# A change to a kernel

A Trainium2 kernel in raw Bass. Each change is traced through the code before it is run; then its result is given, and at the end why.

## The inputs

From the reference program:

~~~python
kernel_name = 'mk_cond_seq_d4_seqx_r4_a05c5b'
~~~

The reference program's inputs, by name, type and shape:

~~~text
x: float32 [4, 512, 512]
cond_2048: float32 [4, 512]
pos_BxS: int32 [4, 512]
mask_1x1xSxS_ff0: float32 [1, 1, 512, 512]
L0_cond_W_ada: float32 [1024, 512]
L0_cond_b_ada: float32 [1024]
L0_cond_Wq: float32 [512, 512]
L0_cond_Wkd: float32 [128, 512]
L0_cond_Wku: float32 [128, 128]
L0_cond_Wvu: float32 [128, 128]
L0_cond_Wo: float32 [512, 512]
L1_cond_ln1_w: float32 [512]
L1_cond_ln1_tw: float32 [512, 512]
L1_cond_ln2_w: float32 [512]
L1_cond_ln2_tw: float32 [512, 512]
L1_cond_Wq: float32 [512, 512]
L1_cond_Wk: float32 [64, 512]
L1_cond_Wv: float32 [64, 512]
L1_cond_Wo: float32 [512, 512]
L1_cond_Wg: float32 [2048, 512]
L1_cond_Wu: float32 [2048, 512]
L1_cond_Wd: float32 [512, 2048]
L2_cond_Wqkv: float32 [1536, 512]
L2_cond_q_bias: float32 [512]
L2_cond_v_bias: float32 [512]
L2_cond_scale_mul_log: float32 [1, 16, 1, 1]
L2_cond_Wproj: float32 [512, 512]
L2_cond_bproj: float32 [512]
L2_cond_Wada: float32 [3072, 512]
L2_cond_bada: float32 [3072]
L2_cond_Wfc1: float32 [2048, 512]
L2_cond_bfc1: float32 [2048]
L2_cond_Wfc2: float32 [512, 2048]
L2_cond_bfc2: float32 [512]
L3_cond_W1: float32 [8, 64, 256]
L3_cond_b1: float32 [8, 256]
L3_cond_W2: float32 [8, 256, 64]
L3_cond_b2: float32 [8, 64]
L3_cond_emb_W: float32 [512, 1024]
L3_cond_emb_b: float32 [1024]
L3_cond_ln_g: float32 [512]
L3_cond_ln_b: float32 [512]
L3_cond_out_W: float32 [512, 512]
L3_cond_out_b: float32 [512]
~~~

## The kernel

This version passes the check below. Parts that the changes do not touch are left out, as marked.

~~~python
from contextlib import ExitStack
import numpy as np
# ... lines 3 to 8 stand in the diff
AX_X = mybir.AxisListType.X
P = 128
B, T, D = 4, 512, 512
C = D // P
TT = T // P
HID = 2048
HC = 256
NCH = HID // HC
# ... lines 17 to 19 left out
class Step:
    n = {}
    def pe(self, k, e, b, at): pass
    def act(self, k, e, b, at): pass
    def dve(self, k, e, b, at): pass
    def pool(self, k, e, b, at): pass
def start_wait(k, e, at, *names):
    for name in names:
# ... lines 28 to 38 stand in the diff
        start_wait(k, e, at, "act", "dve", "pool")
        if not s.rms:
            for c in range(C):
                mm = e.matmul(k.bank(0), k.ones[:], s.src(b, c), start=c == 0, stop=c == C - 1)
            mm.then_inc(k.done["pe"], 1)
        for c in range(C):
            e.wait_ge(k.done["act"], at["act"] + c + 1)
            mm = e.matmul(k.bank(1), k.ones[:], k.t1[:, c, :], start=c == 0, stop=c == C - 1)
# ... lines 47 to 67 stand in the diff
            if not s.rms:
                e.wait_ge(k.done["dve"], at["dve"] + c + 1)
            e.activation(k.t1[:, c, :], s.centred(k, b, c), ACT.Square).then_inc(k.done["act"], 1)
        e.wait_ge(k.done["pe"], at["pe"] + s.n["pe"])
        e.activation(k.sd[:], k.bank(1), ACT.Sqrt, bias=s.eps, scale=1.0)\
            .then_inc(k.done["act"], 1)
# ... lines 74 to 85 stand in the diff
    def __init__(s, groups, mats, put_act, put_dve, width=T, only=None, load=None):
        s.groups, s.mats, s.put_act, s.put_dve, s.width, s.only = groups, mats, put_act, put_dve, width, only
        s.load = load
        to_act = [s.by(g) == "act" for g in range(groups)]
        s.n = {"pe": groups, "act": sum(to_act), "dve": groups - sum(to_act)}
# ... lines 91 to 94 left out
    def pe(s, k, e, b, at):
        start_wait(k, e, at, "act", "dve", "pool")
        if s.load is not None:
            e.wait_ge(*s.load)
        for g in range(s.groups):
# ... lines 100 to 102 left out
            mats = s.mats(b, g)
            for i, (lhsT, rhs) in enumerate(mats):
                mm = e.matmul(k.bank(g % 4)[:, 0:s.width], lhsT, rhs,
                              start=i == 0, stop=i == len(mats) - 1)
            mm.then_inc(k.done["pe"], 1)
    def act(s, k, e, b, at):
        if s.n["act"]:
            start_wait(k, e, at, "act", "dve", "pe", "pool")
        for g in range(s.groups):
            if s.by(g) == "act":
                e.wait_ge(k.done["pe"], at["pe"] + g + 1)
                s.put_act(e, b, g, k.bank(g % 4)[:, 0:s.width]).then_inc(k.done["act"], 1)
    def dve(s, k, e, b, at):
        if s.n["dve"]:
            start_wait(k, e, at, "act", "dve", "pe", "pool")
        for g in range(s.groups):
            if s.by(g) == "dve":
                e.wait_ge(k.done["pe"], at["pe"] + g + 1)
                s.put_dve(e, b, g, k.bank(g % 4)[:, 0:s.width]).then_inc(k.done["dve"], 1)
class Rope(Step):
    def __init__(s, tiles, perm, cos, sin):
        s.tiles, s.perm, s.cos, s.sin = tiles, perm, cos, sin
        s.n = {"pe": len(tiles), "dve": 2 * len(tiles), "pool": len(tiles)}
    def pe(s, k, e, b, at):
        start_wait(k, e, at, "act", "dve", "pool")
        for g, z in enumerate(s.tiles):
            if g >= 4:
                e.wait_ge(k.done["dve"], at["dve"] + g - 3)
            e.matmul(k.bank(g % 4), s.perm, z, start=True, stop=True).then_inc(k.done["pe"], 1)
    def dve(s, k, e, b, at):
        start_wait(k, e, at, "act", "dve", "pe", "pool")
        for g in range(len(s.tiles)):
            e.wait_ge(k.done["pe"], at["pe"] + g + 1)
            e.tensor_tensor(k.ropet[:, g, :], k.bank(g % 4), s.sin, ALU.mult).then_inc(k.done["dve"], 1)
        for g, z in enumerate(s.tiles):
            e.wait_ge(k.done["dve"], at["dve"] + g + 1)
            e.wait_ge(k.done["pool"], at["pool"] + g + 1)
            e.tensor_tensor(z, z, k.ropet[:, g, :], ALU.add).then_inc(k.done["dve"], 1)
    def pool(s, k, e, b, at):
        start_wait(k, e, at, "act", "dve", "pe", "pool")
        for g, z in enumerate(s.tiles):
            e.wait_ge(k.done["pe"], at["pe"] + g + 1)
            e.tensor_tensor(z, z, s.cos, ALU.mult).then_inc(k.done["pool"], 1)
class Angles(Step):
# ... lines 147 to 152 left out
    def dve(s, k, e, b, at):
        start_wait(k, e, at, "act", "dve", "pe", "pool")
        done = [0]
        def inc(ins):
            done[0] += 1
            ins.then_inc(k.done["dve"], 1)
# ... lines 159 to 163 left out
        for src, parts, out in ((ang, (s.C1, s.C2, s.C3), k.sint), (r, (s.C1, s.C2), k.cost)):
            inc(e.tensor_scalar(kk, src, 1 / (2 * np.pi), s.MAGIC, ALU.mult, ALU.add))
            inc(e.tensor_scalar(kk, kk, s.MAGIC, None, ALU.subtract))
            for part in parts:
                inc(e.scalar_tensor_tensor(out=r, in0=kk, scalar=-part, in1=src, op0=ALU.mult, op1=ALU.add))
                src = r
# ... lines 170 to 173 left out
    def act(s, k, e, b, at):
        start_wait(k, e, at, "act", "dve", "pe", "pool")
        e.wait_ge(k.done["dve"], at["dve"] + s.n["dve"])
        e.activation(k.sinr[:], k.sint, ACT.Sin).then_inc(k.done["act"], 1)
        e.activation(k.cosr[:], k.cost, ACT.Sin).then_inc(k.done["act"], 1)
class Sign(Step):
    n = {"dve": 1}
    def dve(s, k, e, b, at):
        start_wait(k, e, at, "act", "dve", "pe", "pool")
        e.tensor_scalar(k.sinr[:], k.sinr[:], k.sign[:, 0:1], None, ALU.mult).then_inc(k.done["dve"], 1)
class QKNorm(Step):
# ... lines 185 to 197 left out
    def act(s, k, e, b, at):
        start_wait(k, e, at, "act", "dve", "pe", "pool")
        for g in range(2 * C + 1):
            if g < 2 * C:
                if g >= 4:
                    e.wait_ge(k.done["pe"], at["pe"] + g - 3)
                e.activation(k.t1[:, g % 4, :], s.tile(k, g), ACT.Square).then_inc(k.done["act"], 1)
            if g >= 1:
# ... lines 206 to 209 left out
                e.activation(k.ropet[:, f % 4, :], k.bank(f % 4), ACT.Sqrt).then_inc(k.done["act"], 1)
    def dve(s, k, e, b, at):
        start_wait(k, e, at, "act", "dve", "pe", "pool")
        for g in range(2 * C):
# ... lines 214 to 220 left out
            scale = k.smul[:, g:g + 1] if g < C else 1.0
            e.scalar_tensor_tensor(out=z, in0=z, scalar=scale, in1=r, op0=ALU.mult, op1=ALU.mult)\
                .then_inc(k.done["dve"], 1)
class Attention(Step):
    def __init__(s, H, q_of, k_of, v_of, dv, bias_loaded, tiles_of):
        s.bias_loaded, biased = bias_loaded, bias_loaded is not None
        s.H, s.q_of, s.k_of, s.v_of, s.dv, s.biased, s.tiles_of = H, q_of, k_of, v_of, dv, biased, tiles_of
        s.U = TT * H
        s.pe_order, s.act_order, s.dve_order = [], [], []
        for t in range(s.U + 8):
            if t < s.U:
                s.pe_order.append(("scores", t))
                s.dve_order.append(("max", t))
                s.act_order.append(("exp", t))
            if 0 <= t - 2 < s.U:
                s.pe_order.append(("turn", t - 2))
                (s.act_order if t % 2 == 0 else s.dve_order).append(("copy", t - 2))
            if 0 <= t - 3 < s.U:
                s.pe_order.append(("values", t - 3))
            if t >= 4 and (t - 4) % H == H - 1 and t - 4 < s.U:
                s.dve_order += [("recip", (t - 4) // H), ("norm", (t - 4) // H)]
            if t >= 6 and (t - 6) % H == H - 1 and t - 6 < s.U:
                s.pe_order.append(("outturn", (t - 6) // H))
                s.act_order.append(("outcopy", (t - 6) // H))
        s.i = {}
        for name, order in (("pe", s.pe_order), ("act", s.act_order), ("dve", s.dve_order)):
            for n, op in enumerate(order):
                s.i[op] = (name, n + 1)
        s.n = {"pe": len(s.pe_order), "act": len(s.act_order), "dve": len(s.dve_order)}
    def wait(s, k, e, at, kind, index):
        name, n = s.i[(kind, index)]
        e.wait_ge(k.done[name], at[name] + n)
    def S(s, k, u):
# ... lines 254 to 256 left out
    def pe(s, k, e, b, at):
        start_wait(k, e, at, "act", "dve", "pool")
        for kind, u in s.pe_order:
            if kind == "scores":
                if u >= 3:
                    s.wait(k, e, at, "max" if s.biased else "exp", u - 3)
                i, h = u // s.H, u % s.H
                mm = e.matmul(s.S(k, u), s.q_of(h, i), s.k_of(h, s.tiles_of(i)), start=True, stop=True)
            elif kind == "turn":
                s.wait(k, e, at, "exp", u)
                if u >= 2:
                    s.wait(k, e, at, "copy", u - 2)
                for j in range(s.tiles_of(u // s.H)):
                    mm = e.transpose(k.bank(3 + u % 2)[:, j * P:(j + 1) * P],
                                     k.Pb[:, u % 3, j * P:(j + 1) * P], k.ident[:])
            elif kind == "values":
                i, h = u // s.H, u % s.H
                s.wait(k, e, at, "copy", u)
                if h == 0 and i >= 2:
                    s.wait(k, e, at, "norm", i - 2)
                n = s.tiles_of(i)
                for j in range(n):
                    mm = e.matmul(s.O(k, i)[:, h * s.dv:(h + 1) * s.dv],
                                  k.PT[:, u % 3, j * P:(j + 1) * P], s.v_of(h, j),
                                  start=j == 0, stop=j == n - 1)
            else:
                s.wait(k, e, at, "norm", u)
                if u >= 1:
                    s.wait(k, e, at, "outcopy", u - 1)
                for c in range(C):
                    mm = e.transpose(k.bank(7)[:, c * P:(c + 1) * P],
                                     k.hN[:, u, c * P:(c + 1) * P], k.ident[:])
            mm.then_inc(k.done["pe"], 1)
    def dve(s, k, e, b, at):
        start_wait(k, e, at, "act", "dve", "pe", "pool")
        for kind, u in s.dve_order:
            if kind == "max":
                s.wait(k, e, at, "scores", u)
                if u >= 3:
                    s.wait(k, e, at, "turn", u - 3)
                    s.wait(k, e, at, "exp", u - 3)
                w = P * s.tiles_of(u // s.H)
                if s.biased:
                    e.wait_ge(s.bias_loaded, 16)
                    ins = e.tensor_tensor_reduce(k.Pb[:, u % 3, 0:w], s.S(k, u), k.bias[:, u // s.H, 0:w],
                                                 -1.0, 3.0e38, ALU.add, ALU.min, k.nmax[:, u:u + 1])
                else:
                    ins = e.tensor_reduce(k.nmax[:, u:u + 1], s.S(k, u), AX_X, ALU.max, negate=True)
            elif kind == "copy":
                s.wait(k, e, at, "turn", u)
                if u >= 3:
                    s.wait(k, e, at, "values", u - 3)
                w = P * s.tiles_of(u // s.H)
                ins = e.tensor_copy(k.PT[:, u % 3, 0:w], k.bank(3 + u % 2)[:, 0:w])
            elif kind == "recip":
                s.wait(k, e, at, "exp", u * s.H + s.H - 1)
                ins = e.reciprocal(k.rsum[:, u * s.H:(u + 1) * s.H], k.sums[:, u * s.H:(u + 1) * s.H])
            else:
                s.wait(k, e, at, "recip", u)
                s.wait(k, e, at, "values", u * s.H + s.H - 1)
                ins = e.tensor_tensor(
                    k.hN[:, u, :].rearrange("p (h d) -> p h d", h=s.H),
                    s.O(k, u).rearrange("p (h d) -> p h d", h=s.H),
                    k.rsum[:, u * s.H:(u + 1) * s.H].unsqueeze(2).to_broadcast([P, s.H, s.dv]), ALU.mult)
            ins.then_inc(k.done["dve"], 1)
    def act(s, k, e, b, at):
        start_wait(k, e, at, "act", "dve", "pe", "pool")
        for kind, u in s.act_order:
            if kind == "exp":
                s.wait(k, e, at, "max", u)
                w = P * s.tiles_of(u // s.H)
                src = k.Pb[:, u % 3, 0:w] if s.biased else s.S(k, u)
                if not s.biased and u >= 3:
                    s.wait(k, e, at, "turn", u - 3)
                ins = e.activation(k.Pb[:, u % 3, 0:w], src, ACT.Exp, bias=k.nmax[:, u:u + 1],
                                   scale=-1.0 if s.biased else 1.0, accum_out=k.sums[:, u:u + 1])
            elif kind == "copy":
                s.wait(k, e, at, "turn", u)
                if u >= 3:
                    s.wait(k, e, at, "values", u - 3)
                w = P * s.tiles_of(u // s.H)
                ins = e.activation(k.PT[:, u % 3, 0:w], k.bank(3 + u % 2)[:, 0:w], ACT.Copy)
            else:
                s.wait(k, e, at, "outturn", u)
# ... lines 341 to 395 stand in the diff
    ctx = ExitStack()
    with ctx:
        def sb(name, shape, dt=F32):
            return ctx.enter_context(nc.sbuf_tensor("sb_" + name, shape, dt))
        def sem(name):
            return ctx.enter_context(nc.semaphore(name))
        k = Kit()
# ... lines 403 to 425 stand in the diff
        k.blockones = sb("blockones", [P, P])
        k.freq = sb("freq", [P, 1])
        k.sign = sb("sign", [P, 1])
        k.nmax = sb("nmax", [P, 64])
        k.sums = sb("sums", [P, 64])
        k.rsum = sb("rsum", [P, 64])
        k.smul = sb("smul", [P, C])
        cond = sb("cond", [P, 2, C, B])
        ADA = 48
        mod = sb("mod", [P, ADA, B])
        modb = sb("modb", [P, ADA])
        cols = sb("cols", [P, 80])
# ... lines 438 to 444 stand in the diff
        l_w = [sem(f"l_w{i}") for i in range(4)]
        l_bias = [sem(f"l_bias{i}") for i in range(2)]
        k.l_pos = sem("l_pos")
        l_vb = sem("l_vb")
        l_m = [sem(f"l_m{i}") for i in range(2)]
        s_zero = sem("s_zero")
# ... lines 451 to 457 stand in the diff
        R = lambda i, c: k.R[:, i, c, :]
        COLS = [("L1_cond_ln1_w", 4), ("L1_cond_ln2_w", 4), ("L2_cond_q_bias", 4), ("L2_cond_bproj", 4),
                ("L2_cond_bfc1", 16), ("L2_cond_bfc2", 4), ("L3_cond_b1", 16), ("L3_cond_b2", 4),
                ("L3_cond_ln_g", 4), ("L3_cond_ln_b", 4), ("L3_cond_out_b", 4)]
        col, o = {}, 0
        for name, n in COLS:
            col[name] = cols[:, o:o + n]
# ... lines 465 to 467 left out
        def view(w, base, width, n=C):
            return w[:, base:base + n * width].rearrange("p (c m) -> p c m", c=n)
        wq0, wkd, wo0 = view(W0, 0, D), view(W0, 2048, P), view(W0, 2560, D)
        wku, wvu = W0[:, 4608:5120], W0[:, 5120:5248]
        wq1, wk1, wv1, wo1 = view(W1, 0, D), view(W1, 2048, P), view(W1, 2560, 64), view(W1, 2816, D)
        wqkv2, wo2 = view(W0, 0, 3 * D), view(W0, 6144, D)
        w1e, w2e = view(W1, 0, P, ET), view(W1, 2048, P, ET)
        wout3 = view(W1, 4096, D)
        def rows(name):
            return a[name].rearrange("(c p) m -> p c m", p=P)
        def copies(dst, scale=lambda g: 1.0, bias=None):
            def put_act(e, b, g, bank):
                if bias is None:
                    return e.activation(dst(b, g), bank, ACT.Copy, scale=scale(g))
# ... lines 482 to 486 left out
        def residual(bias=None, gamma=None):
# ... lines 488 to 498 left out
        class Ada(Step):
            n = {"pe": 12}
            def pe(s, k, e, b, at):
                e.wait_ge(l_cond, 16)
                for j in range(12):
                    if j == 4:
                        e.wait_ge(k.done["dve"], 2)
                    e.wait_ge(l_m[j % 2], 16 * (j // 2 + 1))
                    w = k.WM[:, j % 2, 0:C * D].rearrange("p (c m) -> p c m", c=C)
                    for t in range(4):
                        for c in range(C):
                            mm = e.matmul(k.bank(0)[:, 4 * (4 * j + t):4 * (4 * j + t) + 4],
                                          w[:, c, t * P:(t + 1) * P], cond[:, int(j >= 4), c, :],
                                          start=c == 0, stop=c == C - 1)
                    mm.then_inc(k.done["pe"], 1)
            def act(s, k, e, b, at):
                e.wait_ge(l_cond, 16)
                e.activation(cond[:, 1, :, :], cond[:, 0, :, :], ACT.Silu).then_inc(k.done["act"], 1)
                e.wait_ge(l_const, 16 * n_const)
                e.activation(k.smul[:], k.smul[:], ACT.Exp).then_inc(k.done["act"], 1)
            def dve(s, k, e, b, at):
                e.memset(eps5[:], 1e-5).then_inc(k.done["dve"], 1)
                e.wait_ge(k.done["act"], 1)
                e.memset(eps6[:], 1e-6).then_inc(k.done["dve"], 1)
        Ada.n = {"pe": 12, "act": 2, "dve": 2}
        class Mods(Step):
            n = {"dve": 13}
            def dve(s, k, e, b, at):
                done = [0]
                def inc(ins):
                    done[0] += 1
                    ins.then_inc(k.done["dve"], 1)
# ... lines 531 to 537 left out
                for t0, n in ((0, 4), (8, 8), (24, 8), (40, 4)):
                    m = mod[:, t0:t0 + n, :]
                    inc(e.tensor_scalar(m, m, 1.0, None, ALU.add))
                inc(e.tensor_tensor(comb[:, 0], mod[:, 8:12, :], wide(col["L1_cond_ln1_w"]), ALU.mult))
                inc(e.tensor_tensor(comb[:, 1], mod[:, 12:16, :], wide(col["L1_cond_ln2_w"]), ALU.mult))
                inc(e.tensor_tensor(comb[:, 2], mod[:, 20:24, :], wide(col["L2_cond_bfc2"]), ALU.mult))
                inc(e.tensor_tensor(comb[:, 5], mod[:, 16:20, :], wide(col["L2_cond_bproj"]), ALU.mult))
                inc(e.tensor_tensor(comb[:, 3], mod[:, 40:44, :], wide(col["L3_cond_ln_g"]), ALU.mult))
                inc(e.tensor_tensor(comb[:, 4], mod[:, 40:44, :], wide(col["L3_cond_ln_b"]), ALU.mult))
                inc(e.tensor_tensor(comb[:, 4], comb[:, 4], mod[:, 44:48, :], ALU.add))
                assert done[0] == s.n["dve"], done
        v0 = k.R[:, 2, :, 0:P]
        v1 = k.R[:, 2, :, 0:64]
        v2 = k.R[:, 2, :, :]
        def attention(H, dv, khead, vhead, v, bias_loaded, tiles_of):
            d = D // H
            per = P // d
            return Attention(
                H,
                lambda h, i: k.R[d * (h % per):d * (h % per + 1), 0, h // per, i * P:(i + 1) * P],
                lambda h, n: k.R[d * (h % per):d * (h % per + 1), 1, khead(h), 0:n * P],
                lambda h, j: v[:, j, dv * vhead(h):dv * (vhead(h) + 1)], dv, bias_loaded, tiles_of)
        all_tiles = lambda i: TT
        def kv0(b, g):
            if g < C:
# ... lines 563 to 569 stand in the diff
                           lambda g: float(1 / np.sqrt(np.float32(32))) if g < C else 1.0), load=(l_w[0], 80)),
            Linear(C, kv0, *copies(lambda b, g: R(1, g))),
            Linear(TT, lambda b, g: kv0(b, g + C), *copies(lambda b, g: v0[:, g, :]), width=P),
            Rope([R(0, c) for c in range(C)], perm[:, 0, :], k.cosr[:], k.sinr[:]),
            Rope([R(1, c) for c in range(C)], perm[:, 0, :], k.cosr[:], k.sinr[:]),
            attention(16, 32, lambda h: h // 4, lambda h: h // 4, v0, l_bias[0], lambda i: i + 1),
# ... lines 576 to 582 stand in the diff
                   *copies(lambda b, g: R(1, 0))),
            Linear(TT, lambda b, g: [(k.hN[:, c, g * P:(g + 1) * P], wv1[:, c, :]) for c in range(C)],
                   *copies(lambda b, g: v1[:, g, :]), width=64),
            Rope([R(0, c) for c in range(C)], perm[:, 1, :], k.cosr[:], k.sinr[:]),
            Rope([R(1, 0)], perm[:, 1, :], k.cosr[:], k.sinr[:]),
# ... lines 588 to 594 stand in the diff
                start_wait(k, e, at, "act", "dve", "pe", "pool")
                e.wait_ge(l_vb, 16)
                for j in range(TT):
                    e.tensor_tensor(v2[:, j, :], v2[:, j, :], vbias, ALU.add).then_inc(k.done["pool"], 1)
        class ProjBias(Step):
            n = {"act": C}
            def act(s, k, e, b, at):
                start_wait(k, e, at, "act", "dve", "pe", "pool")
                for c in range(C):
# ... lines 604 to 610 stand in the diff
            Linear(C, lambda b, g: dense(wqkv2, hsrc)(b, g + C), *copies(lambda b, g: R(1, g))),
            Linear(TT, lambda b, g: [(k.hN[:, c, g * P:(g + 1) * P], wqkv2[:, c, 2 * D:3 * D])
                                     for c in range(C)],
                   *copies(lambda b, g: v2[:, g, :])),
            ValueBias(),
            QKNorm(),
            attention(16, 32, lambda h: h // 4, lambda h: h, v2, l_bias[1], all_tiles),
# ... lines 618 to 624 stand in the diff
            return e.activation(hide[:, g, :], bank, ACT.Gelu, bias=gelu_bias[:, g:g + 1], scale=1.0)
        layer3 = [
            Linear(ET, lambda b, g: [(w1e[:, g, :], k.xs(b, g // 4))], gelu_put, None, only="act",
# ... lines 628 to 646 stand in the diff
            starts.append(dict(total))
# ... lines 648 to 655 stand in the diff
        def wait_all(e, p):
            for name in NAMES:
                if starts[p][name]:
                    e.wait_ge(k.done[name], starts[p][name])
        def engine(e, name, first, last):
            for (stages, looped), start in list(zip(phases, starts))[first:last]:
                if not any(st.n.get(name, 0) or st.n == {} for st in stages):
                    continue
                per = {n: sum(st.n.get(n, 0) for st in stages) for n in NAMES}
                def body(b):
                    at = {n: start[n] + (b * per[n] if looped else 0) for n in NAMES}
                    for st in stages:
                        PICK[name](st)(k, e, b, at)
                        at = {n: at[n] + st.n.get(n, 0) for n in NAMES}
                if looped:
                    for b in range(B):
# ... lines 672 to 674 left out
        def run_pool(e, first, last):
            engine(e, "pool", first, last)
        block = ctx.enter_context(nc.Block())
        @block.sync
        def _(e):
# ... lines 680 to 683 left out
            for name, count in blocks:
                for j in range(count):
                    if n >= 2:
                        e.wait_ge(k.done["pe"], n - 1)
                    e.dma_start(k.WM[:, n % 2, 0:C * D].rearrange("p (c m) -> p c m", c=C),
                                rows(name)[:, :, j * D:(j + 1) * D]).then_inc(l_m[n % 2], 16)
                    n += 1
                    if n == 1:
                        for c in range(C):
                            e.dma_start(x[:, c, :, :], a["x"][c * P:(c + 1) * P]).then_inc(l_x, 16)
            def wait_phase(p):
# ... lines 695 to 713 stand in the diff
                per = {n: sum(st.n.get(n, 0) for st in layer3) for n in NAMES}
                e.wait_ge(k.done["dve"], starts[L3P]["dve"] + (b + 1) * per["dve"])
                e.dma_start(out[:, :, one(b), :], x[:, :, one(b), :]).then_inc(s_out, 16)
            e.wait_ge(s_out, 16 * B)
        @block.gpsimd
        def _(e):
# ... lines 720 to 727 left out
            for name, _ in COLS:
                e.dma_start(col[name], a[name]).then_inc(l_const, 16)
# ... lines 730 to 734 left out
            e.dma_start(k.bias[:], a["mask0"].rearrange("(i p) t -> p i t", p=P)).then_inc(l_bias[0], 16)
            for dst, name in ((wq0, "L0_cond_Wq"), (wkd, "L0_cond_Wkd"), (wo0, "L0_cond_Wo")):
                e.dma_start(dst, rows(name)).then_inc(l_w[0], 16)
            e.dma_start(wku, a["L0_cond_Wku"]).then_inc(l_w[0], 16)
            e.dma_start(wvu, a["L0_cond_Wvu"]).then_inc(l_w[0], 16)
            for dst, name in ((wq1, "L1_cond_Wq"), (wk1, "L1_cond_Wk"), (wv1, "L1_cond_Wv"), (wo1, "L1_cond_Wo")):
                e.dma_start(dst, rows(name)).then_inc(l_w[1], 16)
            run_pool(e, 0, L1P)
# ... lines 743 to 752 stand in the diff
                src1 = a["L3_cond_W1"].rearrange("(q h) l (t f) -> h l q t f", h=2, t=2)[half]
                dst1 = w1e[64 * half:64 * half + 64].rearrange("l (q h t) f -> l q h t f", h=2, t=2)[:, :, half]
                src2 = a["L3_cond_W2"].rearrange("(q h) (t p) l -> h p q t l", h=2, t=2)[half]
                dst2 = w2e.rearrange("p (q h t) l -> p q h t l", h=2, t=2)[:, :, half, :,
                                                                          64 * half:64 * half + 64]
                for q in range(4):
# ... lines 759 to 769 stand in the diff
            e.wait_ge(l_x, 16 * C)
            e.wait_ge(l_const, 16 * n_const)
            engine(e, "pe", 1, len(phases))
        @block.vector
        def _(e):
            engine(e, "dve", 0, 1)
            e.wait_ge(l_x, 16 * C)
            engine(e, "dve", 1, len(phases))
        @block.scalar
        def _(e):
            engine(e, "act", 0, 1)
            e.wait_ge(l_x, 16 * C)
            engine(e, "act", 1, len(phases))
def _layout(inputs):
    g = {n: np.asarray(v) for n, v in inputs.items()}
    T_ = lambda w: np.ascontiguousarray(w.T)
    column = lambda v: np.ascontiguousarray(v.reshape(-1, P).T)
    o = {"x": np.ascontiguousarray(g["x"].transpose(2, 0, 1)), "condT": T_(g["cond_2048"]),
         "pos": g["pos_BxS"], "mask": np.ascontiguousarray(g["mask_1x1xSxS_ff0"][0, 0])}
    for n in ("L0_cond_W_ada", "L0_cond_Wq", "L0_cond_Wkd", "L0_cond_Wvu", "L0_cond_Wo", "L1_cond_ln1_tw",
              "L1_cond_ln2_tw", "L1_cond_Wq", "L1_cond_Wv", "L1_cond_Wo", "L1_cond_Wg", "L1_cond_Wu",
              "L1_cond_Wd", "L2_cond_Wqkv", "L2_cond_Wproj", "L2_cond_Wada", "L2_cond_Wfc1", "L2_cond_Wfc2"):
# ... lines 792 to 803 left out
def _constants():
# ... lines 805 to 819 left out
    hidden = (np.abs(i[None] - i[:, None]) > 64) & ~(i % 64 == 0)[None] | (i[None] // P > i[:, None] // P)
# ... lines 821 to 834 left out
~~~

## The check

Each version is built for the chip and then run in the instruction-level simulator with its race detector on. The run must end, and the outputs must be finite and agree with the reference within bounds. A version can fail by a data race, a semaphore race, a deadlock, NaN or inf, wrong values, a read of memory that it has not written, or a refusal by the build. The simulator fills memory that was never written with NaN and refuses most reads of bytes that still belong to an earlier tile.

## Change 1, to the kernel above

~~~diff
--- before.py
+++ after.py
@@ -3,6 +3,7 @@
 import concourse.bass as bass
 from concourse import mybir
 F32 = mybir.dt.float32
+F32R = mybir.dt.float32r
 I32 = mybir.dt.int32
 ALU = mybir.AluOpType
 ACT = mybir.ActivationFunctionType
@@ -28,11 +29,12 @@
         if not (isinstance(at[name], int) and at[name] == 0):
             e.wait_ge(k.done[name], at[name])
 class Norm(Step):
-    def __init__(s, src, out, A, Bias, eps, rms=False, func=None, extra=None):
-        s.src, s.out, s.A, s.Bias, s.eps, s.rms, s.extra = src, out, A, Bias, eps, rms, extra
+    def __init__(s, src, A, Bias, eps, rms=False, func=None, pair=None, extra=None):
+        s.src, s.A, s.Bias, s.eps, s.rms, s.pair, s.extra = src, A, Bias, eps, rms, pair, extra
         s.func = func or ACT.Identity
-        m = 0 if rms else 1
-        s.n = {"pe": 1 + m, "dve": m * C + 1 + C, "act": C + 1 + m * C + (C if extra is not None else 0)}
+        s.m = 0 if rms else 1
+        s.n = {"pe": 1 + s.m, "dve": s.m * C + 1 + C + (C if pair else 0),
+               "act": C + 1 + s.m * C + (C if pair else 0) + (C if extra else 0)}
     def centred(s, k, b, c):
         return s.src(b, c) if s.rms else k.hN[:, c, :]
     def pe(s, k, e, b, at):
@@ -47,21 +49,25 @@
         mm.then_inc(k.done["pe"], 1)
     def dve(s, k, e, b, at):
         start_wait(k, e, at, "act", "dve", "pe", "pool")
-        n = 0
+        n = s.m * C
         if not s.rms:
             e.wait_ge(k.done["pe"], at["pe"] + 1)
             for c in range(C):
                 e.tensor_tensor(k.hN[:, c, :], s.src(b, c), k.bank(0), ALU.subtract)\
                     .then_inc(k.done["dve"], 1)
-            n = C
         e.wait_ge(k.done["act"], at["act"] + C + 1)
         e.reciprocal(k.rstd[:], k.sd[:]).then_inc(k.done["dve"], 1)
         e.wait_ge(k.done["dve"], at["dve"] + n + 1)
         for c in range(C):
-            out = s.out(b, c) if s.rms else k.hN[:, c, :]
-            e.scalar_tensor_tensor(out=out, in0=s.centred(k, b, c), scalar=s.A(b, c),
+            e.scalar_tensor_tensor(out=k.hN[:, c, :], in0=s.centred(k, b, c), scalar=s.A(b, c),
                                    in1=k.rstd[:], op0=ALU.mult, op1=ALU.mult)\
                 .then_inc(k.done["dve"], 1)
+        if s.pair:
+            for c in range(C):
+                e.wait_ge(k.done["act"], at["act"] + C + 1 + s.m * C + c + 1)
+                high = s.pair[0](b, c).bitcast(F32)
+                e.tensor_tensor(s.pair[1](b, c), k.hN[:, c, :], high, ALU.subtract)\
+                    .then_inc(k.done["dve"], 1)
     def act(s, k, e, b, at):
         start_wait(k, e, at, "act", "dve", "pe", "pool")
         for c in range(C):
@@ -74,12 +80,18 @@
         if not s.rms:
             for c in range(C):
                 e.wait_ge(k.done["dve"], at["dve"] + C + 1 + c + 1)
-                e.activation(s.out(b, c), k.hN[:, c, :], s.func, bias=s.Bias(b, c), scale=1.0)\
+                e.activation(k.hN[:, c, :], k.hN[:, c, :], s.func, bias=s.Bias(b, c), scale=1.0)\
                     .then_inc(k.done["act"], 1)
+        if s.pair:
+            for c in range(C):
+                if s.rms:
+                    e.wait_ge(k.done["dve"], at["dve"] + 1 + c + 1)
+                else:
+                    e.wait_ge(k.done["act"], at["act"] + C + 1 + c + 1)
+                e.activation(s.pair[0](b, c), k.hN[:, c, :], ACT.Copy).then_inc(k.done["act"], 1)
         if s.extra is not None:
+            e.wait_ge(k.done["dve"], at["dve"] + s.m * C + 1 + C)
             for c in range(C):
-                if c == 0:
-                    e.wait_ge(k.done["dve"], at["dve"] + s.n["dve"])
                 e.activation(s.src(b, c), s.src(b, c), ACT.Identity, bias=s.extra(b, c), scale=1.0)\
                     .then_inc(k.done["act"], 1)
 class Linear(Step):
@@ -341,55 +353,136 @@
                 ins = e.activation(k.t1[:, :, u * P:(u + 1) * P],
                                    k.bank(7).rearrange("p (c q) -> p c q", c=C), ACT.Copy)
             ins.then_inc(k.done["act"], 1)
-class MlpChunk(Step):
-    def __init__(s, j, slot, gated, load, hbias=None, gamma=None):
-        s.j, s.slot, s.gated, s.load, s.hbias, s.gamma = j, slot, gated, load, hbias, gamma
+class Ordered(Step):
+    def number(s, orders):
+        s.orders = orders
+        s.i = {op: (name, n + 1) for name, order in orders.items() for n, op in enumerate(order)}
+        s.n = {name: len(order) for name, order in orders.items()}
+    def wait(s, k, e, at, kind, index):
+        name, n = s.i[(kind, index)]
+        e.wait_ge(k.done[name], at[name] + n)
+def three(wh, wl, xh, xl):
+    return [(wh, xh), (wh, xl), (wl, xh)]
+class Mlp(Ordered):
+    def __init__(s, gated, pieces, loaded, hbias=None, gamma=None):
+        s.gated, s.pieces, s.loaded, s.hbias, s.gamma = gated, pieces, loaded, hbias, gamma
+        s.S = NCH * B
         s.ups = 2 if gated else 1
-        s.n = {"pe": 2 * s.ups + C, "act": 2, "dve": (2 if gated else 0) + C}
+        pe, act, dve = [], [], []
+        for p in range(len(pieces)):
+            dve += [("high", p), ("low", p)]
+        for st in range(s.S + 1):
+            if st < s.S:
+                pe += [("up", (st, t, w)) for t in range(2) for w in range(s.ups)]
+                for t in range(2):
+                    act.append(("act", (st, t)))
+                    if gated:
+                        dve.append(("gate", (st, t)))
+                    act.append(("hidden high", (st, t)))
+                    dve.append(("hidden low", (st, t)))
+                j, b = divmod(st, B)
+                if j + 1 < NCH and b in (1, 2):
+                    for p in range(len(pieces)):
+                        if b == 1 + p % 2:
+                            dve += [("high", (j + 1) * len(pieces) + p), ("low", (j + 1) * len(pieces) + p)]
+            if st >= 1:
+                pe += [("down", (st - 1, m)) for m in range(C)]
+                dve += [("add", (st - 1, m)) for m in range(C)]
+        s.number({"pe": pe, "act": act, "dve": dve})
+    def split_free(s, k, e, at, n):
+        j = n // len(s.pieces)
+        if j >= 2:
+            s.wait(k, e, at, "down", ((j - 1) * B - 1, C - 1))
     def pe(s, k, e, b, at):
         start_wait(k, e, at, "act", "dve", "pool")
-        e.wait_ge(*s.load)
-        up = k.WM[:, s.slot, 0:C * s.ups * HC].rearrange("p (c m) -> p c m", c=C)
-        down = k.WM[:, s.slot, 2 * C * HC:2 * C * HC + 2 * D].rearrange("p (t m) -> p t m", t=2)
-        for t in range(2):
-            for w in range(s.ups):
-                for c in range(C):
-                    mm = e.matmul(k.bank(s.ups * t + w), up[:, c, w * HC + t * P:w * HC + (t + 1) * P],
-                                  k.h2(b, c), start=c == 0, stop=c == C - 1)
+        for kind, index in s.orders["pe"]:
+            if kind == "up":
+                st, t, w = index
+                j, q = divmod(st, B)
+                if q == 0 and t == 0 and w == 0:
+                    s.wait(k, e, at, "low", (j + 1) * len(s.pieces) - 1)
+                if st >= 1:
+                    s.wait(k, e, at, "gate" if s.gated else "act", (st - 1, t))
+                    if not s.gated:
+                        s.wait(k, e, at, "hidden high", (st - 1, t))
+                mats = [m for c in range(C) for m in
+                        three(*[s.up(v, j % 2, c, w, t) for v in range(2)], k.HH(q, c), k.HL(q, c))]
+                for i, (lhsT, rhs) in enumerate(mats):
+                    mm = e.matmul(k.bank(s.ups * t + w), lhsT, rhs, start=i == 0, stop=i == len(mats) - 1)
                 mm.then_inc(k.done["pe"], 1)
-        for t in range(2):
-            if s.gated:
-                e.wait_ge(k.done["dve"], at["dve"] + t + 1)
             else:
-                e.wait_ge(k.done["act"], at["act"] + t + 1)
-            for m in range(C):
-                mm = e.matmul(k.bank(4 + m), down[:, t, m * P:(m + 1) * P], k.hid[:, t, :],
-                              start=t == 0, stop=t == 1)
-                if t == 1:
-                    mm.then_inc(k.done["pe"], 1)
+                st, m = index
+                j = st // B
+                if m == 0:
+                    s.wait(k, e, at, "hidden low", (st, 1))
+                if st >= 1:
+                    s.wait(k, e, at, "add", (st - 1, m))
+                mats = [mt for t in range(2) for mt in
+                        three(*[s.down(v, j % 2, t, m) for v in range(2)],
+                              k.hidH[:, st % 2, t, :], k.hidL[:, st % 2, t, :])]
+                for i, (lhsT, rhs) in enumerate(mats):
+                    mm = e.matmul(k.bank(4 + m), lhsT, rhs, start=i == 0, stop=i == len(mats) - 1)
+                mm.then_inc(k.done["pe"], 1)
     def act(s, k, e, b, at):
         start_wait(k, e, at, "act", "dve", "pe", "pool")
-        for t in range(2):
-            e.wait_ge(k.done["pe"], at["pe"] + s.ups * t + 1)
-            if s.gated:
-                e.activation(k.sg[:, t, :], k.bank(2 * t), ACT.Silu).then_inc(k.done["act"], 1)
+        for kind, (st, t) in s.orders["act"]:
+            if kind == "act":
+                s.wait(k, e, at, "up", (st, t, 0))
+                if st >= 2:
+                    s.wait(k, e, at, "hidden low", (st - 2, t))
+                if s.gated:
+                    if st >= 1:
+                        s.wait(k, e, at, "gate", (st - 1, t))
+                    ins = e.activation(k.t1[:, t, :], k.bank(2 * t), ACT.Silu)
+                else:
+                    ins = e.activation(k.hN[:, 2 * (st % 2) + t, :], k.bank(t), ACT.Gelu_apprx_tanh,
+                                       bias=s.hbias[:, 2 * (st // B) + t:2 * (st // B) + t + 1], scale=1.0)
             else:
-                e.activation(k.hid[:, t, :], k.bank(t), ACT.Gelu_apprx_tanh,
-                             bias=s.hbias[:, 2 * s.j + t:2 * s.j + t + 1], scale=1.0)\
-                    .then_inc(k.done["act"], 1)
+                s.wait(k, e, at, "gate" if s.gated else "act", (st, t))
+                if st >= 2:
+                    s.wait(k, e, at, "down", (st - 2, C - 1))
+                ins = e.activation(k.hidH[:, st % 2, t, :], k.hN[:, 2 * (st % 2) + t, :], ACT.Copy)
+            ins.then_inc(k.done["act"], 1)
     def dve(s, k, e, b, at):
         start_wait(k, e, at, "act", "dve", "pe", "pool")
-        if s.gated:
-            for t in range(2):
-                e.wait_ge(k.done["act"], at["act"] + t + 1)
-                e.wait_ge(k.done["pe"], at["pe"] + 2 * t + 2)
-                e.tensor_tensor(k.hid[:, t, :], k.sg[:, t, :], k.bank(2 * t + 1), ALU.mult)\
-                    .then_inc(k.done["dve"], 1)
-        for m in range(C):
-            e.wait_ge(k.done["pe"], at["pe"] + 2 * s.ups + m + 1)
-            e.scalar_tensor_tensor(out=k.xs(b, m), in0=k.bank(4 + m),
-                                   scalar=1.0 if s.gamma is None else s.gamma(b, m),
-                                   in1=k.xs(b, m), op0=ALU.mult, op1=ALU.add).then_inc(k.done["dve"], 1)
+        for kind, index in s.orders["dve"]:
+            if kind == "high":
+                sem, value = s.loaded(index)
+                e.wait_ge(sem, value)
+                s.split_free(k, e, at, index)
+                j, p = divmod(index, len(s.pieces))
+                o, w = s.pieces[p]
+                ins = e.tensor_copy(k.Wsplit[0][:, j % 2, o:o + w], k.staged(index, w))
+            elif kind == "low":
+                s.wait(k, e, at, "high", index)
+                j, p = divmod(index, len(s.pieces))
+                o, w = s.pieces[p]
+                ins = e.tensor_tensor(k.Wsplit[1][:, j % 2, o:o + w], k.staged(index, w),
+                                      k.Wsplit[0][:, j % 2, o:o + w].bitcast(F32), ALU.subtract)
+            elif kind == "gate":
+                st, t = index
+                s.wait(k, e, at, "act", index)
+                s.wait(k, e, at, "up", (st, t, 1))
+                if st >= 2:
+                    s.wait(k, e, at, "hidden high", (st - 2, t))
+                ins = e.tensor_tensor(k.hN[:, 2 * (st % 2) + t, :], k.t1[:, t, :], k.bank(2 * t + 1), ALU.mult)
+            elif kind == "hidden low":
+                st, t = index
+                s.wait(k, e, at, "hidden high", index)
+                if st >= 2:
+                    s.wait(k, e, at, "down", (st - 2, C - 1))
+                ins = e.tensor_tensor(k.hidL[:, st % 2, t, :], k.hN[:, 2 * (st % 2) + t, :],
+                                      k.hidH[:, st % 2, t, :].bitcast(F32), ALU.subtract)
+            else:
+                st, m = index
+                q = st % B
+                s.wait(k, e, at, "down", index)
+                if st >= B:
+                    s.wait(k, e, at, "add", (st - B, m))
+                ins = e.scalar_tensor_tensor(out=k.xs(q, m), in0=k.bank(4 + m),
+                                             scalar=1.0 if s.gamma is None else s.gamma(q, m),
+                                             in1=k.xs(q, m), op0=ALU.mult, op1=ALU.add)
+            ins.then_inc(k.done["dve"], 1)
 class Kit:
     pass
 def conditioned_stack(nc, a, out):
@@ -403,23 +496,13 @@
         psum = ctx.enter_context(nc.psum_tensor("banks", [P, 8, 512], F32))
         k.bank = lambda i: psum[:, i, :]
         x = sb("x", [P, C, B, T])
-        k.R = sb("R", [P, 4, C, T])
         k.hN = sb("hN", [P, C, T])
         k.t1 = sb("t1", [P, C, T])
         k.sd = sb("sd", [P, T])
         k.rstd = sb("rstd", [P, T])
-        k.Pb = sb("Pb", [P, 3, T])
-        k.PT = sb("PT", [P, 3, T])
-        W0 = sb("W0", [P, C * 2048])
-        W1 = sb("W1", [P, C * 1536])
-        k.WM = sb("WM", [P, 2, 3072])
-        k.hid = sb("hid", [P, 2, T])
-        k.sg = sb("sg", [P, 2, T])
-        k.bias = sb("bias", [P, TT, T])
+        k.WM = sb("WM", [P, 2, 2048])
         k.cosr = sb("cos", [P, T])
         k.sinr = sb("sin", [P, T])
-        k.cost, k.sint = k.PT[:, 0, :], k.PT[:, 1, :]
-        k.pos = k.bias[:, :, :].bitcast(I32)
         k.ident = sb("ident", [P, P])
         k.ones = sb("ones", [P, P])
         perm = sb("perm", [P, 2, P])
@@ -438,7 +521,27 @@
         eps5 = sb("eps5", [P, 1])
         eps6 = sb("eps6", [P, 1])
         comb = sb("comb", [P, 6, C, B])
-        vbias = k.sg[:, 0, :]
+        with ExitStack() as shared:
+            def over(name, shape, dt=F32):
+                return shared.enter_context(nc.sbuf_tensor("sb_" + name, shape, dt))
+            k.R = over("R", [P, 4, C, T])
+            k.Pb = over("Pb", [P, 3, T])
+            k.PT = over("PT", [P, 3, T])
+            W0 = over("W0", [P, C * 2048])
+            W1 = over("W1", [P, C * 1536])
+            k.bias = over("bias", [P, TT, T])
+            vb = over("vb", [P, T])
+        with ExitStack() as shared:
+            Hs = [over(f"H{i}", [P, C, B, T], F32R) for i in range(2)]
+            k.Wsplit = [over(f"Ws{i}", [P, 2, 3072], F32R) for i in range(2)]
+            k.hidH = over("hidH", [P, 2, 2, T], F32R)
+            k.hidL = over("hidL", [P, 2, 2, T], F32R)
+        k.HH = lambda b, c: Hs[0][:, c, b, :]
+        k.HL = lambda b, c: Hs[1][:, c, b, :]
+        k.staged = lambda n, w: k.WM[:, n % 2, 0:w]
+        k.cost, k.sint = k.PT[:, 0, :], k.PT[:, 1, :]
+        vbias = vb[:]
+        k.pos = k.bias[:, :, :].bitcast(I32)
         k.ropet = k.R[:, 3, :, :]
         k.done = {n: sem(n + "_done") for n in NAMES}
         l_x, l_const, l_cond = sem("l_x"), sem("l_const"), sem("l_cond")
@@ -451,7 +554,6 @@
         s_out = sem("s_out")
         one = lambda b: bass.ds(b, 1)
         k.xs = lambda b, c: x[:, c, one(b), :].rearrange("p o t -> p (o t)")
-        k.h2 = lambda b, c: k.R[:, c, one(b), :].rearrange("p o t -> p (o t)")
         modc = lambda tile: (lambda b, c: mod[:, tile + c, one(b)])
         combc = lambda i: (lambda b, c: comb[:, i, c, one(b)])
         hN = lambda b, c: k.hN[:, c, :]
@@ -563,7 +665,7 @@
                 return [(wku[:, g * P:(g + 1) * P], R(3, 0))]
             return [(R(3, 0)[:, (g - C) * P:(g - C + 1) * P], wvu)]
         layer0 = [
-            Norm(k.xs, hN, modc(0), modc(4), eps5[:, 0:1]),
+            Norm(k.xs, modc(0), modc(4), eps5[:, 0:1]),
             Linear(C + 1, lambda b, g: dense(wq0, hsrc)(b, g) if g < C else
                    [(wkd[:, c, :], hsrc(c)) for c in range(C)],
                    *copies(lambda b, g: R(0, g) if g < C else R(3, 0),
@@ -576,7 +678,7 @@
             Linear(C, dense(wo0, asrc), *residual(), only="dve"),
         ]
         layer1a = [
-            Norm(k.xs, hN, combc(0), None, eps6[:, 0:1], rms=True),
+            Norm(k.xs, combc(0), None, eps6[:, 0:1], rms=True),
             Angles(), Sign(),
             Linear(C, dense(wq1, hsrc), *copies(lambda b, g: R(0, g), lambda g: 0.125), load=(l_w[1], 64)),
             Linear(1, lambda b, g: [(wk1[:, c, :], hsrc(c)) for c in range(C)],
@@ -588,7 +690,7 @@
             attention(8, 64, lambda h: 0, lambda h: 0, v1, None, all_tiles),
             Linear(C, dense(wo1, asrc), *residual(), only="dve"),
         ]
-        norm1b = [Norm(k.xs, k.h2, combc(1), None, eps6[:, 0:1], rms=True)]
+        norm1b = [Norm(k.xs, combc(1), None, eps6[:, 0:1], rms=True, pair=(k.HH, k.HL))]
         class ValueBias(Step):
             n = {"pool": TT}
             def pool(s, k, e, b, at):
@@ -604,7 +706,7 @@
                     e.activation(k.xs(b, c), k.xs(b, c), ACT.Identity, bias=combc(5)(b, c), scale=1.0)\
                         .then_inc(k.done["act"], 1)
         layer2a = [
-            Norm(k.xs, hN, modc(24), modc(32), eps6[:, 0:1]),
+            Norm(k.xs, modc(24), modc(32), eps6[:, 0:1]),
             Linear(C, dense(wqkv2, hsrc), *copies(lambda b, g: R(0, g),
                                                   bias=lambda g: col["L2_cond_q_bias"][:, g:g + 1]),
                    load=(l_w[2], 32)),
@@ -618,7 +720,7 @@
             Linear(C, dense(wo2, asrc), *residual(gamma=modc(16)), only="dve"),
             ProjBias(),
         ]
-        norm2b = [Norm(k.xs, k.h2, modc(28), modc(36), eps6[:, 0:1], extra=combc(2))]
+        norm2b = [Norm(k.xs, modc(28), modc(36), eps6[:, 0:1], pair=(k.HH, k.HL), extra=combc(2))]
         hide = k.R[:, :, :, :].rearrange("p a c t -> p (a c) t")
         gelu_bias = col["L3_cond_b1"]
         def gelu_put(e, b, g, bank):
@@ -628,19 +730,28 @@
                    load=(l_w[3], 16 * 17)),
             Linear(C, lambda b, g: [(w2e[:, 4 * g + i, :], hide[:, 4 * g + i, :]) for i in range(4)],
                    *copies(hN, bias=lambda g: col["L3_cond_b2"][:, g:g + 1])),
-            Norm(hN, hN, combc(3), combc(4), eps5[:, 0:1], func=ACT.Silu),
+            Norm(hN, combc(3), combc(4), eps5[:, 0:1], func=ACT.Silu),
             Linear(C, dense(wout3, hsrc), *residual(lambda g: col["L3_cond_out_b"][:, g:g + 1]), only="dve"),
         ]
+        l_m_at, seen = {1: [], 2: []}, [16 * 6, 16 * 6]
+        for layer, loads in ((1, [2, 1] * NCH), (2, [2] * NCH)):
+            for n, m in enumerate(loads):
+                seen[n % 2] += 16 * m
+                l_m_at[layer].append(seen[n % 2])
+        def up(layer_ups):
+            return lambda v, slot, c, w, t: k.Wsplit[v][:, slot, (c * layer_ups + w) * HC + t * P:
+                                                        (c * layer_ups + w) * HC + (t + 1) * P]
+        def down(base):
+            return lambda v, slot, t, m: k.Wsplit[v][:, slot, base + t * D + m * P:base + t * D + (m + 1) * P]
         phases = [([Ada(), Mods()], False), (layer0, True), (layer1a, True), (norm1b, True)]
-        for j in range(NCH):
-            n = 12 + j
-            phases.append(([MlpChunk(j, n % 2, True, (l_m[n % 2], 16 * (n // 2 + 1) if n < 12 else
-                                                     16 * 6 + 48 * ((n - 12) // 2 + 1)))], True))
+        mlp1 = Mlp(True, [(0, 2 * C * HC), (2 * C * HC, 2 * D)], loaded=lambda n: (l_m[n % 2], l_m_at[1][n]))
+        mlp2 = Mlp(False, [(0, 2 * C * HC)], loaded=lambda n: (l_m[n % 2], l_m_at[2][n]),
+                   hbias=col["L2_cond_bfc1"], gamma=modc(20))
+        mlp1.up, mlp1.down = up(2), down(2 * C * HC)
+        mlp2.up, mlp2.down = up(1), down(C * HC)
+        phases.append(([mlp1], False))
         phases += [(layer2a, True), (norm2b, True)]
-        base2 = 16 * 6 + 48 * (NCH // 2)
-        for j in range(NCH):
-            phases.append(([MlpChunk(j, j % 2, False, (l_m[j % 2], base2 + 32 * (j // 2 + 1)),
-                                     col["L2_cond_bfc1"], modc(20))], True))
+        phases.append(([mlp2], False))
         phases.append((layer3, True))
         starts, total = [], dict.fromkeys(NAMES, 0)
         for stages, looped in phases:
@@ -648,8 +759,7 @@
             for n in NAMES:
                 total[n] += (B if looped else 1) * sum(st.n.get(n, 0) for st in stages)
         starts.append(dict(total))
-        FIRST1, FIRST2 = 4, 4 + NCH + 2
-        L0P, L1P, L2P, L3P = 1, 2, 4 + NCH, len(phases) - 1
+        L1P, M1P, L2P, M2P, L3P = 2, 4, 5, 7, 8
         PICK = {"pe": lambda st: st.pe, "act": lambda st: st.act, "dve": lambda st: st.dve,
                 "pool": lambda st: st.pool}
         n_const = 8 + len(COLS) + len(MODB) + 1
@@ -695,19 +805,30 @@
                 for name in NAMES:
                     if starts[p][name]:
                         e.wait_ge(k.done[name], starts[p][name])
+            def slot_free(stage, phase, n):
+                name, i = stage.i[("low", n - 2)]
+                e.wait_ge(k.done[name], starts[phase][name] + i)
             for j in range(NCH):
-                e.wait_ge(k.done["pe"], 12 if j < 2 else starts[FIRST1 + j - 1]["pe"])
-                up = k.WM[:, j % 2, 0:2 * C * HC].rearrange("p (c w m) -> p c w m", c=C, w=2)
+                if j == 0:
+                    e.wait_ge(k.done["pe"], 12)
+                else:
+                    slot_free(mlp1, M1P, 2 * j)
+                wup = k.WM[:, 0, :].rearrange("p (c w m) -> p c w m", c=C, w=2)
                 for w, name in enumerate(("L1_cond_Wg", "L1_cond_Wu")):
-                    e.dma_start(up[:, :, w, :], rows(name)[:, :, j * HC:(j + 1) * HC]).then_inc(l_m[j % 2], 16)
-                e.dma_start(k.WM[:, j % 2, 2 * C * HC:2 * C * HC + 2 * D].rearrange("p (t m) -> p t m", t=2),
-                            rows("L1_cond_Wd")[:, 2 * j:2 * j + 2, :]).then_inc(l_m[j % 2], 16)
+                    e.dma_start(wup[:, :, w, :], rows(name)[:, :, j * HC:(j + 1) * HC]).then_inc(l_m[0], 16)
+                if j:
+                    slot_free(mlp1, M1P, 2 * j + 1)
+                e.dma_start(k.WM[:, 1, 0:2 * D].rearrange("p (t m) -> p t m", t=2),
+                            rows("L1_cond_Wd")[:, 2 * j:2 * j + 2, :]).then_inc(l_m[1], 16)
             for j in range(NCH):
-                e.wait_ge(k.done["pe"], starts[FIRST1 + NCH - 1 + j]["pe"] if j < 2 else
-                          starts[FIRST2 + j - 1]["pe"])
+                if j < 2:
+                    name, i = mlp1.i[("low", 2 * NCH - 2 + j)]
+                    e.wait_ge(k.done[name], starts[M1P][name] + i)
+                else:
+                    slot_free(mlp2, M2P, j)
                 e.dma_start(k.WM[:, j % 2, 0:C * HC].rearrange("p (c m) -> p c m", c=C),
                             rows("L2_cond_Wfc1")[:, :, j * HC:(j + 1) * HC]).then_inc(l_m[j % 2], 16)
-                e.dma_start(k.WM[:, j % 2, 2 * C * HC:2 * C * HC + 2 * D].rearrange("p (t m) -> p t m", t=2),
+                e.dma_start(k.WM[:, j % 2, C * HC:C * HC + 2 * D].rearrange("p (t m) -> p t m", t=2),
                             rows("L2_cond_Wfc2")[:, 2 * j:2 * j + 2, :]).then_inc(l_m[j % 2], 16)
             wait_phase(L3P)
             with e.Fori(0, B) as b:
@@ -743,10 +864,15 @@
             wait_all(e, L1P)
             e.dma_start(k.pos, a["pos"].rearrange("b t -> (b t)").partition_broadcast(P)
                         .rearrange("p (b t) -> p b t", b=B)).then_inc(k.l_pos, 16)
+            run_pool(e, L1P, L2P)
+            wait_all(e, L2P)
             e.dma_start(wqkv2, rows("L2_cond_Wqkv")).then_inc(l_w[2], 16)
             e.dma_start(wo2, rows("L2_cond_Wproj")).then_inc(l_w[2], 16)
-            run_pool(e, L1P, L1P + 1)
-            wait_all(e, L1P + 1)
+            e.dma_start(k.bias[:], a["mask"].rearrange("(i p) t -> p i t", p=P)).then_inc(l_bias[1], 16)
+            e.dma_start(vbias, a["L2_cond_v_bias"].rearrange("o d -> (o d)").partition_broadcast(P))\
+                .then_inc(l_vb, 16)
+            run_pool(e, L2P, L3P)
+            wait_all(e, L3P)
             e.memset(W1[:, 0:4096], 0.0).then_inc(s_zero, 1)
             e.wait_ge(s_zero, 2)
             for half in range(2):
@@ -759,11 +885,7 @@
                     e.dma_start(dst1[:, q], src1[:, q]).then_inc(l_w[3], 16)
                     e.dma_start(dst2[:, q], src2[:, q]).then_inc(l_w[3], 16)
             e.dma_start(wout3, rows("L3_cond_out_W")).then_inc(l_w[3], 16)
-            e.dma_start(k.bias[:], a["mask"].rearrange("(i p) t -> p i t", p=P)).then_inc(l_bias[1], 16)
-            wait_all(e, L2P)
-            e.dma_start(vbias, a["L2_cond_v_bias"].rearrange("o d -> (o d)").partition_broadcast(P))\
-                .then_inc(l_vb, 16)
-            run_pool(e, L1P + 1, len(phases))
+            run_pool(e, L3P, len(phases))
         @block.tensor
         def _(e):
             engine(e, "pe", 0, 1)
~~~

### Trace

1. Hunks in order.
- `F32R` alias added.
- `Norm` loses `out` and always works in `k.hN`. `pair` adds C Copies on ACT and C subtracts on DVE; counts and the `extra` wait change.
- `MlpChunk` becomes `Ordered`/`Mlp`: 32 steps in one phase, banks 0-3 (up) and 4-7 (down), buffers Wsplit, hidH, hidL, hN, t1.
- `WM` slots shrink to 2048; `hid` and `sg` go.
- R, Pb, PT, W0, W1, bias, vb share space with H0, H1, Ws0, Ws1, hidH, hidL.
- `l_m_at`, phases and phase constants are rebuilt.
- Sync loads wait on `low` counts; gpsimd moves wqkv2, wo2 and mask after L2P, where vbias already stood, and layer 3 weights after L3P.

2. Does the space fit? Bytes per partition: x 32768, hN 8192, t1 8192, sd 2048, rstd 2048, WM 16384, cos and sin 4096 give 73728. Ident, ones, perm, blockones: 2560. nmax, sums, rsum 768; smul 16; cond 128; mod 768; modb 192; cols 320; comb 384; freq, sign, two eps 16. Subtotal 78880. First overlay: 32768+6144+6144+32768+24576+8192+2048 = 112640. Second: 65536+49152+8192+8192 = 131072. The larger makes 209952. The Trainium skill's SBUF page leaves about 208 KiB, 212992. About 3 KB remain, and rounding a few tiny columns uses little of it.

3. Overlay offsets: H0 lies exactly on R; H1 (32768 to 65536) on Pb, PT and part of W0; Ws0 to 90112 on W0 and W1; Ws1 to 114688 on W1, bias, vb. hidH and hidL lie past the first overlay. `over` reads `shared` at call time, so the second `with` uses the new stack. Is anything in the first overlay live in phases 3 and 4? wo1 (W1) and the positions (bias) are last used in layer1a. `norm1b` begins with `start_wait(k, e, at, "act", "dve", "pe", "pool")` on both writing engines, with `at` past all four trips of layer1a. That covers the readers.

4. Phases: 0 Ada/Mods, 1 layer0, 2 layer1a, 3 norm1b, 4 mlp1, 5 layer2a, 6 norm2b, 7 mlp2, 8 layer3. The constants 2, 4, 5, 7, 8 match. Could a gpsimd load overwrite split weights still in use? wqkv2, mask and vbias follow `wait_all(e, L2P)`, totals through phase 4; the W1 memset follows `wait_all(e, L3P)`, totals through phase 7. The earlier loads of W0, W1 and mask0 are consumed by phases 1 and 2, and `k.pos` by Angles. The first s_zero increment is in a left-out line; `wait_ge(s_zero, 2)` is unchanged. Does delaying these loads make a cycle? PE waits `l_w[2]` 32 only in phase 5, and gpsimd needs only phases 0 to 4. Pool steps are split 0-1, 2-4, 5-7, 8, each once.

5. Norm with rms and pair: dve n = 0+1+4+4 = 9, act 4+1+0+4 = 9. DVE issues the reciprocal, four products, then four subtracts after act 5+c+1. ACT issues squares 1-4, sqrt 5, copies 6-9, copy c waiting dve 1+c+1. Matching. With mean: dve 4+1+4+4 = 13; act 4+1+4+4+4 = 17. ACT identity c waits dve 5+c+1, copy c waits act 5+c+1, and DVE's subtract waits act 9+c+1. `extra` rewrites x after dve 9; DVE's reads of x are its first four, and PE's finished before those. All positional callers drop `out`, and layer 3 keeps `func=ACT.Silu` after eps.

6. Loads. Initial `seen` is 96,96 from six Ada loads each. Layer 1: slot 0 gets two DMAs per chunk, 128, 160 and on to 352; slot 1 gets one, 112 up to 224. Layer 2: chunk 0 on slot 0 384, chunk 1 on slot 1 256. The sync lines issue exactly that. Could a later DMA's increments fill an earlier wait? The next load of a slot is issued only after `low` of index n-2, which follows the wait on that earlier total. Between layers, `("low", 14 + j)` are the last readers of slots 0 and 1. First load: `pe` 12, after Ada.

7. Layout. Up columns: staged `(c w m)` puts w at (2c+w)*256, as `up(2)` reads; down sits at 2048+t*512+m*128, ending at 3072. Layer 2: up at 256c, down base 1024, ending at 2048, the piece's full width. Every read Wsplit column is written by `high`/`low` first.

8. Wsplit reuse: chunk j=2 waits down(3,3), the final reader of chunk 0. In DVE order this stands at st=5; PE has down(3) after up(4), and down(3) needs hidden low(3,1) and add(2), both earlier on DVE. Last chunk, j=7: split at st=25 and 26, needs down(23), again earlier. Up at st=28 waits its last `low`.

9. Mlp trips, gated. st=0: up fills 0,1 then 2,3; Silu reads bank 0 into t1[0]; gate multiplies with bank 1 into hN[0]; high and low follow. st=1 uses hN[2,3]; up waits gate(0,t), itself after Silu, so both banks are free. st=2 reuses hN[0]: Silu(2,0) waits hidden low(0,0), gate waits Silu, so DVE's own old read is ordered too. hidH[0] waits down(0,3), which waits hidden low(0,1), DVE's read of hidH. PE sees DVE's hidden low(st,1); its predecessors on DVE and the ACT high copies stand behind it.

10. Is there a cycle? Hidden low(st) needs hidden high(st), which needs down(st-2). PE issues that before up(st), and it needs add(st-3), issued by DVE in its iteration st-2. Last: st=32 issues only down(31) and add(31). No engine waits for its own later item.

11. Ungated: Gelu reads bank t into hN[2*(st%2)+t]; hidden low(st-2,t) guards it. `up` waits act and hidden high(st-1,t). hbias index 2*(st//4)+t reaches 15 of 16. Add(st,m) reads bank 4+m, waits add(st-4,m) for x; down(st) waits add(st-1,m). PSUM: no two engines share a bank unordered.

12. Operands: DVE and ACT write SBUF tensors typed F32R, and DVE rereads the high ones through `.bitcast(F32)`; both matmul operands are F32R, the output is F32 in one 2 KiB bank. Each DVE op has at most one PSUM tensor, and SBUF inputs start at partition 0. What F32R rounds to, the Trainium skill does not say; high*high, high*low and low*high lose only the low*low product. Is the low part stale? It subtracts the rounded value written before, after a wait.

13. Removed names: `k.hid`, `k.sg`, `k.h2`, FIRST1 and FIRST2 have no printed use left; left-out lines stand unchanged. WM is read only to 2048 in Ada.

14. Weighing: no fault followed. The riskiest access is the F32R overlay on layer weights, closed by `start_wait` in norm1b and `wait_all(e, L2P)`. The residual doubts are the builder's view of F32R and the tight space. The forecast is a pass.

Verdict before the run: it passes the check (chance of passing: 83 in 100).

### Result

The version passed the check.

## Why change 1 passed

A near version read memory that it had not written, or went out of bounds:

~~~text
RuntimeError: Attempt to read data for sbuf tensor sb_perm (id: 29) accessed memory that's potentially conflicting with
  - sb_R (line 508, 
~~~

From that version to this one:

~~~diff
--- before.py
+++ after.py
@@ -504,4 +504,22 @@
         k.cosr = sb("cos", [P, T])
         k.sinr = sb("sin", [P, T])
+        k.ident = sb("ident", [P, P])
+        k.ones = sb("ones", [P, P])
+        perm = sb("perm", [P, 2, P])
+        k.blockones = sb("blockones", [P, P])
+        k.freq = sb("freq", [P, 1])
+        k.sign = sb("sign", [P, 1])
+        k.nmax = sb("nmax", [P, 64])
+        k.sums = sb("sums", [P, 64])
+        k.rsum = sb("rsum", [P, 64])
+        k.smul = sb("smul", [P, C])
+        cond = sb("cond", [P, 2, C, B])
+        ADA = 48
+        mod = sb("mod", [P, ADA, B])
+        modb = sb("modb", [P, ADA])
+        cols = sb("cols", [P, 80])
+        eps5 = sb("eps5", [P, 1])
+        eps6 = sb("eps6", [P, 1])
+        comb = sb("comb", [P, 6, C, B])
         with ExitStack() as shared:
             def over(name, shape, dt=F32):
@@ -523,24 +541,6 @@
         k.staged = lambda n, w: k.WM[:, n % 2, 0:w]
         k.cost, k.sint = k.PT[:, 0, :], k.PT[:, 1, :]
+        vbias = vb[:]
         k.pos = k.bias[:, :, :].bitcast(I32)
-        k.ident = sb("ident", [P, P])
-        k.ones = sb("ones", [P, P])
-        perm = sb("perm", [P, 2, P])
-        k.blockones = sb("blockones", [P, P])
-        k.freq = sb("freq", [P, 1])
-        k.sign = sb("sign", [P, 1])
-        k.nmax = sb("nmax", [P, 64])
-        k.sums = sb("sums", [P, 64])
-        k.rsum = sb("rsum", [P, 64])
-        k.smul = sb("smul", [P, C])
-        cond = sb("cond", [P, 2, C, B])
-        ADA = 48
-        mod = sb("mod", [P, ADA, B])
-        modb = sb("modb", [P, ADA])
-        cols = sb("cols", [P, 80])
-        eps5 = sb("eps5", [P, 1])
-        eps6 = sb("eps6", [P, 1])
-        comb = sb("comb", [P, 6, C, B])
-        vbias = vb[:]
         k.ropet = k.R[:, 3, :, :]
         k.done = {n: sem(n + "_done") for n in NAMES}
~~~

The place where it breaks most easily is allocation order. Each `with ExitStack() as shared:` block frees its tensors on exit, so the second block lies over the first. Anything allocated after the blocks would land there too, though R, H0 and the rest go on being used.

This version calls `sb(...)` for every long-lived tensor first. `perm = sb("perm", [P, 2, P])` and the lines down to `comb` stand above the first `with`. The overlay then shares bytes only with itself.

The near version's two hunks differ in just that order: the same `sb` lines stood below both blocks. Its message names the pair, `sb_perm` and `sb_R`. The moved tensors total 5152 bytes per partition, so likely all of them fell inside R's 32768. `Rope` reads `s.perm` in its matmul after `Linear` has written `R(0, g)`.

That freed space is handed out again follows from the code and the message.

Sharing between the two overlay groups is kept safe by time. `start_wait` in the Norm of `norm1b` follows all of layer1a, and `wait_all(e, L2P)` and `wait_all(e, L3P)` precede the later weight loads. What the near version would do on a chip is not run.

The trace in hindsight. The forecast was right. Steps 2 and 3 came nearest: they add the long-lived tensors (78880 bytes) beneath the overlays (112640 and 131072), total 209952, which presumes the order of allocation. The steps do not quote the `sb` lines standing above the `with` blocks, which is what the near version lacked. Steps 3, 4 and 8 to 10 carry the other real risks, overlay reuse in time and the wait cycle, and their numbers recount.



Step 4 rested on a left-out line for the first `s_zero` increment, and step 13 on left-out lines for unprinted uses. The result settles, in the build and the simulator, the doubts about space and about F32R operands; it settles nothing about the chip.

To carry over. When a change puts two groups of SBUF tensors over the same bytes by opening and closing allocation scopes, check that every tensor living across both groups is allocated before the first scope opens, and that waits separate the groups in time.
